# Moving the row-block loads of the front phase from the SP queue to the ACT queue, with the x prefetch and the first operand load re-placed on SP

A Trainium2 kernel in raw Bass, reviewed for correctness before it was run.

## The reference

~~~python
import numpy as np
import jax
import jax.numpy as jnp
def _softmax(x, axis=-1):
    return jax.nn.softmax(x, axis=axis)
def _gelu(x):
    return jax.nn.gelu(x, approximate=True)
def _silu(x):
    return jax.nn.silu(x)
def _sigmoid(x):
    return jax.nn.sigmoid(x)
def _layernorm(x, axis=-1, eps=1e-05):
    m = jnp.mean(x, axis=axis, keepdims=True)
    v = jnp.var(x, axis=axis, keepdims=True)
    return (x - m) / jnp.sqrt(v + eps)
def _scatter_add(tgt, idx, src, axis=0):
    return tgt.at[idx].add(src)
def _segment_sum(src, seg, n):
    return jax.ops.segment_sum(src, seg, n)
kernel_name = 'mk_vit_tower_d1_tok_img1024_r4_cdf952'
def setup_inputs(seed: int=0):
    np.random.seed(seed)
    _w = jnp.asarray
    def _rec_inputs():
        import jax
        import jax.numpy as jnp
        _rk = jax.random.key(seed)
        x = jax.random.uniform(jax.random.fold_in(_rk, 1), (16, 3, 256, 256), jnp.float32, 0.0, 1)
        return x
    x = _rec_inputs()
    def _L0_tok_setup():
        import jax, jax.numpy as jnp
        import numpy as np
        _GRAY_W = (0.2989, 0.587, 0.114)
        key = jax.random.key(seed)
        x = jax.random.uniform(key, (32, 3, 256, 256), dtype=jnp.float32)
        sx = jnp.array([[-3.0, 0.0, 3.0], [-10.0, 0.0, 10.0], [-3.0, 0.0, 3.0]], dtype=jnp.float32)
        scharr = jnp.stack([sx, sx.T])[:, None, :, :]
        return {'x': x, 'scharr': scharr}
    _L0_tok_all = _L0_tok_setup()
    _L0_tok_in = {k: v for k, v in _L0_tok_all.items() if k in ('scharr',)}
    del _L0_tok_all
    def _L0_attn_setup():
        import math
        import jax, jax.numpy as jnp
        import numpy as np
        D_MODEL = 256
        N_HEADS = 16
        D_K = D_MODEL // N_HEADS
        D_C = 64
        B, S = (2, 512)
        key = jax.random.key(seed)
        ks = jax.random.split(key, 7)
        sd = lambda fan_in: 1.0 / math.sqrt(fan_in)
        return {'x': jax.random.normal(ks[0], (B, S, D_MODEL), dtype=jnp.float32), 'W_dq': jax.random.uniform(ks[1], (D_MODEL, D_C), minval=-sd(D_MODEL), maxval=sd(D_MODEL), dtype=jnp.float32), 'W_uq': jax.random.uniform(ks[2], (D_C, N_HEADS * D_K), minval=-sd(D_C), maxval=sd(D_C), dtype=jnp.float32), 'W_dkv': jax.random.uniform(ks[3], (D_MODEL, D_C), minval=-sd(D_MODEL), maxval=sd(D_MODEL), dtype=jnp.float32), 'W_uk': jax.random.uniform(ks[4], (D_C, N_HEADS * D_K), minval=-sd(D_C), maxval=sd(D_C), dtype=jnp.float32), 'W_uv': jax.random.uniform(ks[5], (D_C, N_HEADS * D_K), minval=-sd(D_C), maxval=sd(D_C), dtype=jnp.float32), 'W_o': jax.random.uniform(ks[6], (N_HEADS * D_K, D_MODEL), minval=-sd(N_HEADS * D_K), maxval=sd(N_HEADS * D_K), dtype=jnp.float32)}
    _L0_attn_all = _L0_attn_setup()
    _L0_attn_in = {k: v for k, v in _L0_attn_all.items() if k in ('W_dq', 'W_uq', 'W_dkv', 'W_uk', 'W_uv', 'W_o')}
    del _L0_attn_all
    def _L0_ffn_setup():
        import jax, jax.numpy as jnp
        import numpy as np
        key = jax.random.key(seed)
        kx, kw = jax.random.split(key)
        x = jax.random.normal(kx, (32, 1024, 256), dtype=jnp.float32)
        weight = jax.random.normal(kw, (256, 256), dtype=jnp.float32) * 0.01
        return {'x': x, 'weight': weight}
    _L0_ffn_all = _L0_ffn_setup()
    _L0_ffn_in = {k: v for k, v in _L0_ffn_all.items() if k in ('weight',)}
    del _L0_ffn_all
    return {'x': x, 'L0_tok_scharr': _L0_tok_in['scharr'], 'L0_attn_W_dq': _L0_attn_in['W_dq'], 'L0_attn_W_uq': _L0_attn_in['W_uq'], 'L0_attn_W_dkv': _L0_attn_in['W_dkv'], 'L0_attn_W_uk': _L0_attn_in['W_uk'], 'L0_attn_W_uv': _L0_attn_in['W_uv'], 'L0_attn_W_o': _L0_attn_in['W_o'], 'L0_ffn_weight': _L0_ffn_in['weight']}
def reference(x, L0_tok_scharr, L0_attn_W_dq, L0_attn_W_uq, L0_attn_W_dkv, L0_attn_W_uk, L0_attn_W_uv, L0_attn_W_o, L0_ffn_weight):
    import jax
    import jax.numpy as jnp
    def _L0_tok_ref(x, scharr):
        import jax, jax.numpy as jnp
        import numpy as np
        _GRAY_W = (0.2989, 0.587, 0.114)
        w = jnp.asarray(_GRAY_W, dtype=x.dtype)
        gray = jnp.einsum('bchw,c->bhw', x, w)[:, None]
        edges = jax.lax.conv_general_dilated(gray, scharr, window_strides=(1, 1), padding='SAME', dimension_numbers=('NCHW', 'OIHW', 'NCHW'))
        abs_edges = jnp.sqrt(jnp.square(edges))
        edge = abs_edges.sum(axis=1) / 2
        return edge
    def _L0_attn_ref(x, W_dq, W_uq, W_dkv, W_uk, W_uv, W_o):
        import math
        import jax, jax.numpy as jnp
        import numpy as np
        D_MODEL = 256
        N_HEADS = 16
        D_K = D_MODEL // N_HEADS
        D_C = 64
        B, S = (2, 512)
        Bx, Sx, _ = x.shape
        c_q = x @ W_dq
        Q = (c_q @ W_uq).reshape(Bx, Sx, N_HEADS, D_K)
        c_kv = x @ W_dkv
        K = (c_kv @ W_uk).reshape(Bx, Sx, N_HEADS, D_K)
        V = (c_kv @ W_uv).reshape(Bx, Sx, N_HEADS, D_K)
        scores = jnp.einsum('bqhd,bkhd->bhqk', Q, K) / math.sqrt(D_K)
        causal = jnp.tril(jnp.ones((Sx, Sx), dtype=bool))
        scores = jnp.where(causal, scores, -jnp.inf)
        attn = jax.nn.softmax(scores, axis=-1)
        out = jnp.einsum('bhqk,bkhd->bqhd', attn, V).reshape(Bx, Sx, N_HEADS * D_K)
        return out @ W_o
    def _L0_ffn_ref(x, weight):
        import jax, jax.numpy as jnp
        import numpy as np
        b_weight = jnp.sign(weight)
        return jnp.einsum('bsi,oi->bso', x, b_weight)
    h = _L0_tok_ref(x, L0_tok_scharr)
    h = h + _L0_attn_ref(_layernorm(h, axis=-1), L0_attn_W_dq, L0_attn_W_uq, L0_attn_W_dkv, L0_attn_W_uk, L0_attn_W_uv, L0_attn_W_o)
    h = h + _L0_ffn_ref(_layernorm(h, axis=-1), L0_ffn_weight)
    return h
_drawn_inputs = setup_inputs
def setup_inputs(seed=0):
    import zlib
    import numpy as np
    out = dict(_drawn_inputs(seed))
    spreads = {}
    factors = {'L0_attn_W_dq': 8.0, 'L0_attn_W_uq': 8.0, 'L0_attn_W_uk': 8.0}
    for name, (base, spread) in spreads.items():
        noise = np.random.default_rng([zlib.crc32(name.encode()), seed]).standard_normal(out[name].shape)
        drawn = base * np.exp(spread * noise) if base else spread * noise
        out[name] = jnp.asarray(drawn.astype(out[name].dtype))
    for name, factor in factors.items():
        out[name] = (out[name] * factor).astype(out[name].dtype)
    return out
~~~

## The kernel before

This version passed the check below.

Parts that the change does not touch are left out, as marked.

~~~python
import concourse.bass as bass
from concourse import mybir
from contextlib import ExitStack
F32 = mybir.dt.float32
BF16 = mybir.dt.bfloat16
ALU = mybir.AluOpType
ACT = mybir.ActivationFunctionType
AX = mybir.AxisListType
P = 128
IMAGES = 16
CH = 3
S = 256
D = 256
T = S // P
DC = 64
H = 16
DK = D // H
GRAY = (0.2989, 0.587, 0.114)
EPS = 1e-5
TAPS = 3
FILTERS = 2
RB = 32
NB = S // RB
RI = RB + TAPS - 1
KC = TAPS * RI
W2 = D + 2
PARTS = 3
SLOTS = 2 * PARTS
SLOTS_OF_PART = (slice(0, 5, 4), slice(1, 6, 4), slice(2, 4))
PRODUCTS = 6
FROM_Q = ((0, 0), (1, 0), (0, 2))
FROM_K = ((4, 1), (4, 1), (3, 1))
KQ = PRODUCTS * DK
KM = KQ + PARTS
G = 4
NG = H // G
HALF = H // T
VW = 32
MASK = -3.0e38
SCALE = DK ** -0.5
def held(count):
    return max(count, 0) if isinstance(count, int) else count
class At:
    def __init__(self, j, u, off):
        self.n = 2 * j + (u + off)
        self.slot = (u + off) % 2
        self.turn = j + ((u + off) // 2 + 1)
        self.live = not isinstance(self.n, int) or 0 <= self.n < IMAGES
def steps(engine, step, ahead, behind, first=None, last=None):
    first = -ahead if first is None else first
    last = IMAGES - 1 + behind if last is None else last
    lo = (behind + 3) // 2 * 2
    hi = (IMAGES - ahead) // 2 * 2
    for k in range(first, lo):
        step(k // 2, k % 2)
    if last >= hi:
# ... lines 57 to 61 left out
def build(nc, x, scharr, w_dq, w_uq, w_dkv, w_uk, w_uv, w_o, w_ffn, out):
    gray_dram = nc.dram_tensor("gray_padded", [IMAGES, S + 2, W2], F32, kind="Internal").ap()
    parts_dram = nc.dram_tensor("qk_parts", [IMAGES, SLOTS, T, P, S], BF16, kind="Internal").ap()
    attn_dram = nc.dram_tensor("attn_scratch", [IMAGES, S, D], F32, kind="Internal").ap()
    with ExitStack() as ctx:
        def sb(name, shape, dt=F32):
            return ctx.enter_context(nc.sbuf_tensor(name, shape, dt))
        def sem(name):
            return ctx.enter_context(nc.semaphore(name))
# ... lines 71 to 74 left out
        cap_kq = sb("cap_kq", [P, P])
        band = sb("band", [P, FILTERS, RB])
        w_c = sb("w_c", [P, T, 2 * DC])
        w_q = sb("w_q", [P, T, DK, HALF])
# ... lines 79 to 84 left out
        bank = ctx.enter_context(nc.psum_tensor("bank", [P, 8, 512], F32))
        shared = sb("shared", [P, 8192])
        x_sb = shared[:, 0:2 * CH * T * D].rearrange("p (s c t w) -> p s c t w", s=2, c=CH, t=T)
        rows = shared[:, 4096:8192].rearrange("p (s b w) -> p s b w", s=2, b=NB)
        gray = sb("gray", [P, 2, T, W2])
        edge = sb("edge", [P, T, FILTERS, D])
        stats = sb("stats", [P, T, 6])
# ... lines 92 to 134 left out
        ps_z = [bank[:, b, :].rearrange("p (t d) -> p t d", t=T) for b in (6, 7)]
        taps = neg_max[:, :, :].rearrange("p t h -> p (t h)")[:, 0:FILTERS * TAPS] \
            .rearrange("p (f y) -> p f y", f=FILTERS)
        diag = v_now[:, 0, 0, :, :].rearrange("p h d -> p (h d)")[:, 0:TAPS * RB] \
            .rearrange("p (y m) -> p y m", y=TAPS)
        zeros = v_now[:, 0, 1, :, :].rearrange("p h d -> p (h d)")[0:IMAGES, 0:W2]
        raw_q = v_now[:, 1, 0, :, :].rearrange("p h d -> p (h d)")[:, 0:D]
        raw_k = v_now[:, 1, 0, :, :].rearrange("p h d -> p (h d)")[:, D:2 * D]
        raw_w = a_sb[:, 0, :, :]
        above = a_sb[:, 1, :, :]
        signs = a_t
        ps_w = bank[:, 7, :].rearrange("p (c o) -> p c o", c=T)
        taps_in = sem("taps_in")
        ffn_in = sem("ffn_in")
        up_in = sem("up_in")
        weights_in = sem("weights_in")
        zeroed = sem("zeroed")
        edges_out = sem("edges_out")
        cleared = sem("cleared")
        drawn = sem("drawn")
        padded = sem("padded")
        band_step = sem("band_step")
        band_ready = sem("band_ready")
        compared = sem("compared")
        signed = sem("signed")
        turned = sem("turned")
        up_ready = sem("up_ready")
        sign_ready = sem("sign_ready")
        ones_set = sem("ones_set")
        passed = [sem(f"passed{i}") for i in range(3)]
        x_in = [sem(f"x_in{i}") for i in range(2)]
        gray_out = [sem(f"gray_out{i}") for i in range(2)]
        rows_in = [sem(f"rows_in{i}") for i in range(2)]
        parts_out = [sem(f"parts_out{i}") for i in range(2)]
        bordered = sem("bordered")
        red_done = sem("red_done")
        green_done = sem("green_done")
        gray_done = sem("gray_done")
        filters_done = sem("filters_done")
        abs_done = sem("abs_done")
        h_done = sem("h_done")
        stats_done = sem("stats_done")
        mv_done = sem("mv_done")
        var_done = sem("var_done")
        std_done = sem("std_done")
        rstd_done = sem("rstd_done")
        xn_done = sem("xn_done")
        xt_done = sem("xt_done")
        xt_copied = sem("xt_copied")
        c_done = sem("c_done")
        c_copied = sem("c_copied")
        qk_done = sem("qk_done")
        v_done = sem("v_done")
        v_copied = sem("v_copied")
        part0_done = sem("part0_done")
        rest_done = sem("rest_done")
        part1_done = sem("part1_done")
# ... lines 192 to 211 left out
        attn_done = sem("attn_done")
        attn_out = sem("attn_out")
        a_in = [sem(f"a_in{s}") for s in range(2)]
        z_out = [sem(f"z_out{s}") for s in range(2)]
        at_done = sem("at_done")
        at_copied = sem("at_copied")
        proj_done = sem("proj_done")
        y_done = sem("y_done")
        stats2_done = sem("stats2_done")
        mv2_done = sem("mv2_done")
        var2_done = sem("var2_done")
        std2_done = sem("std2_done")
        rstd2_done = sem("rstd2_done")
        yn_done = sem("yn_done")
        yt_done = sem("yt_done")
        yt_copied = sem("yt_copied")
        ffn_done = sem("ffn_done")
        z_done = sem("z_done")
        block = ctx.enter_context(nc.Block())
        @block.sync
        def _(sp):
            def load_x(a):
                sp.dma_start(x_sb[:, a.slot, :, :, :],
                             x[bass.ds(a.n, 1)].rearrange("a c (t p) w -> p (a c) t w", p=P)
                             ).then_inc(x_in[a.slot], 16)
            def front(j, u):
                later, ahead, done = At(j, u, 4), At(j, u, 2), At(j, u, -3)
                first = isinstance(ahead.n, int) and ahead.n == 0
                if done.live:
                    sp.wait_ge(part2_done, done.n + 1)
                    sp.sem_inc(passed[0])
                    sp.dma_start(parts_dram[bass.ds(done.n, 1)].rearrange("a c t p s -> p (a c t) s"),
                                 parts[:, done.slot, :, :, :].rearrange("p c t s -> p (c t) s")
                                 ).then_inc(parts_out[done.slot], 16)
                if ahead.live:
                    image = ahead.n * ((S + 2) * W2)
                    starts = [image + dx if isinstance(image, int) else sp.snap(image + dx)
                              for dx in range(TAPS)]
                    sp.wait_ge(gray_done, ahead.n + 1)
                    sp.sem_inc(passed[0])
                    sp.dma_start(gray_dram[bass.ds(ahead.n, 1), 1:S + 1, :]
                                 .rearrange("a (t p) w -> p (a t) w", p=P),
                                 gray[:, ahead.slot, :, :]).then_inc(gray_out[ahead.slot], 16)
                    if later.live and not first:
                        load_x(later)
                    sp.wait_ge(filters_done, held(T * (ahead.n - 1)))
                    sp.sem_inc(passed[0])
                    sp.wait_ge(gray_out[ahead.slot], 16 * ahead.turn)
                    sp.sem_inc(passed[0])
                    if isinstance(ahead.n, int) and ahead.n < 2:
                        sp.wait_ge(edges_out, 32)
                        sp.wait_ge(padded, 3)
                    for dx in range(TAPS):
                        sp.dma_start(rows[dx * RI:(dx + 1) * RI, ahead.slot, :, :],
                                     bass.AP(gray_dram.tensor, starts[dx],
                                             [[W2, RI], [RB * W2, NB], [1, D]])
                                     ).then_inc(rows_in[ahead.slot], 16)
                if first:
                    load_x(later)
            block_of_slot = T * P * S
            def load_operands(a, hf):
                image = a.n * (SLOTS * block_of_slot)
                for st, pairs in ((q_st, FROM_Q), (k_st, FROM_K)):
                    for i, (first, stride) in enumerate(pairs):
                        start = image + (first * block_of_slot + hf * P * S)
                        start = start if isinstance(start, int) else sp.snap(start)
                        sp.dma_start(st[i * 2 * DK:(i + 1) * 2 * DK, a.slot, hf * HALF:(hf + 1) * HALF, :],
                                     bass.AP(parts_dram.tensor, start,
                                             [[stride * block_of_slot, 2], [HALF * S, DK], [1, HALF * S]])
                                     ).then_inc(st_in[a.slot][hf], 16)
            def rows_of_max(a, hf):
                sp.wait_ge(mt_copied, 2 * a.n + hf + 1)
                sp.sem_inc(passed[0])
                sp.dma_start(q_st[KQ:KM, a.slot, hf * HALF:(hf + 1) * HALF, :],
                             max_rows[:, :]).then_inc(row_in[hf], 16)
            def attention(j, u):
                ahead, here, done, past = At(j, u, 1), At(j, u, 0), At(j, u, -1), At(j, u, -2)
                if done.live:
                    rows_of_max(done, 1)
                if ahead.live and not (isinstance(ahead.n, int) and ahead.n < 1):
                    sp.wait_ge(k1_done, held(NG * (ahead.n - 2) + 2))
                    sp.sem_inc(passed[0])
                    load_operands(ahead, 0)
                if here.live:
                    rows_of_max(here, 0)
                if ahead.live and not (isinstance(ahead.n, int) and ahead.n < 1):
                    sp.wait_ge(k1_done, held(NG * (ahead.n - 1)))
                    sp.sem_inc(passed[0])
                    load_operands(ahead, 1)
                if past.live:
                    sp.wait_ge(attn_done, T * (past.n + 1))
                    sp.dma_start(attn_dram[bass.ds(past.n, 1)].rearrange("a (t p) d -> p (a t) d", p=P),
                                 attn[:, :, :]).then_inc(attn_out, 16)
            def tail(j, u):
                ahead, done = At(j, u, 2), At(j, u, -1)
                if ahead.live:
                    sp.wait_ge(at_done, held(ahead.n - 1))
                    if isinstance(ahead.n, int):
                        sp.wait_ge(attn_out, 16 * IMAGES if ahead.n >= 2 else 16 * (ahead.n + 3))
                    sp.dma_start(a_sb[:, ahead.slot, :, :],
                                 attn_dram[bass.ds(ahead.n, 1)].rearrange("a (t p) d -> p (a t) d", p=P)
                                 ).then_inc(a_in[ahead.slot], 16)
                if done.live:
                    sp.wait_ge(z_done, done.n + 1)
                    sp.dma_start(out[bass.ds(done.n, 1)].rearrange("a (t p) d -> p (a t) d", p=P),
                                 z[:, done.slot, :, :]).then_inc(z_out[done.slot], 16)
            LAST_X = IMAGES - 4
            load_x(At(0, 0, 0))
            load_x(At(0, 1, 0))
            sp.wait_ge(padded, 1)
            for dx in range(TAPS):
                sp.dma_start(taps[dx * RI:(dx + 1) * RI, :, :].unsqueeze(3),
                             bass.AP(scharr.tensor, scharr.offset + dx,
                                     [[0, RI], [TAPS * TAPS, FILTERS], [TAPS, TAPS], [1, 1]]),
                             allow_slow_non_contiguous=True).then_inc(taps_in, 16)
            sp.wait_ge(zeroed, 1)
            for row in (0, S + 1):
                sp.dma_start(gray_dram[:, row, :], zeros).then_inc(edges_out, 16)
            front(-1, 0)
            sp.dma_start(raw_q[0:DC, :], w_uq).then_inc(up_in, 16)
            sp.dma_start(raw_k[DC:2 * DC, :], w_uk).then_inc(up_in, 16)
            sp.dma_start(w_c[:, :, 0:DC], w_dq.rearrange("(t p) c -> p t c", p=P)).then_inc(weights_in, 16)
            sp.dma_start(w_c[:, :, DC:2 * DC], w_dkv.rearrange("(t p) c -> p t c", p=P)).then_inc(weights_in, 16)
            sp.dma_start(w_v[DC:2 * DC, :], w_uv).then_inc(weights_in, 16)
            sp.dma_start(raw_w, w_ffn.rearrange("(t p) i -> p t i", p=P)).then_inc(ffn_in, 16)
            sp.dma_start(w_out[:, :, :], w_o.rearrange("(t p) n -> p t n", p=P)).then_inc(weights_in, 16)
            steps(sp, front, 4, 3, first=-1, last=LAST_X)
            sp.wait_ge(parts_out[0], 16)
            load_operands(At(0, 0, 0), 0)
            load_operands(At(0, 0, 0), 1)
            for k in range(LAST_X + 1, IMAGES + 3):
                front(k // 2, k % 2)
            for s in range(2):
                sp.wait_ge(parts_out[s], 16 * IMAGES // 2)
            steps(sp, attention, 1, 2, first=0, last=IMAGES)
            for k in (-2, -1):
                tail(k // 2, k % 2)
            attention((IMAGES + 1) // 2, (IMAGES + 1) % 2)
            steps(sp, tail, 2, 1, first=0)
            sp.wait_ge(attn_out, 16 * IMAGES)
            for s in range(2):
                sp.wait_ge(z_out[s], 16 * IMAGES // 2)
        @block.gpsimd
        def _(pool):
            pool.memset(neg_max[:, :, :], 0.0).then_inc(padded, 1)
            for s in range(2):
                pool.wait_ge(padded, s + 1)
                pool.memset(rows[96:P, s, :, :], 0.0).then_inc(padded, 1)
            pool.wait_ge(padded, 3)
            pool.memset(v_now[:, 0, :, :, :], 0.0).then_inc(zeroed, 1)
            pool.memset(gray[:, :, :, 0:1], 0.0)
            pool.memset(gray[:, :, :, W2 - 1:W2], 0.0).then_inc(bordered, 1)
            pool.memset(ident[:, :], 0.0).then_inc(cleared, 1)
            pool.memset(ident_bf[:, :], 0.0).then_inc(cleared, 1)
# ... lines 366 to 368 left out
            pool.wait_ge(zeroed, 1)
            for dx in range(TAPS):
                if dx:
                    pool.wait_ge(drawn, dx)
                pool.affine_select(out=diag, in_=diag, compare_op=ALU.not_equal, fill=1.0,
                                   base=-dx * RI, pattern=[[-1, TAPS], [-1, RB]],
                                   channel_multiplier=1).then_inc(drawn, 1)
            pool.wait_ge(cleared, 5)
# ... lines 377 to 383 left out
            pool.affine_select(out=cap_kq[:, :], in_=cap_kq[:, :], compare_op=ALU.is_ge, fill=MASK,
                               base=0, pattern=[[1, P]], channel_multiplier=-1).then_inc(drawn, 1)
            pool.wait_ge(drawn, TAPS + 5)
            pool.memset(k_st[KQ:KM, :, :, :], 1.0).then_inc(ones_set, 1)
            pool.wait_ge(ones_set, 1)
            def front(j, u):
                done = At(j, u, -2)
                if done.live:
                    pool.wait_ge(part1_done, done.n + 1)
# ... lines 393 to 395 left out
            def cut_max(a, hf):
# ... lines 397 to 400 left out
                pool.wait_ge(mt_done, held(k - 1))
                pool.sem_inc(passed[1])
                pool.tensor_copy(max_parts[:, :, 0, :], neg_max[:, :, heads]).then_inc(cut[0], 1)
                pool.wait_ge(cut[0], k)
                pool.tensor_tensor(max_rest[:, :, :], neg_max[:, :, heads], max_parts[:, :, 0, :],
                                   ALU.subtract).then_inc(cut[1], 1)
                pool.wait_ge(cut[1], k)
                pool.sem_inc(passed[1])
                pool.tensor_copy(max_parts[:, :, 1, :], max_rest[:, :, :]).then_inc(cut[2], 1)
                pool.wait_ge(cut[2], k)
                pool.tensor_tensor(max_parts[:, :, 2, :], max_rest[:, :, :], max_parts[:, :, 1, :],
                                   ALU.subtract).then_inc(cut[3], 1)
            def attention(j, u):
                here, done = At(j, u, 0), At(j, u, -1)
                if done.live:
                    cut_max(done, 1)
                if here.live:
                    cut_max(here, 0)
                    pool.wait_ge(o_done, held(NG * (here.n - 1)))
                    pool.sem_inc(passed[1])
                    for t in range(T):
                        last = pool.tensor_copy(v_now[:, here.slot, t, :, 0:DK],
                                                v_all[:, bass.ds(here.n, 1), t, :]
                                                .rearrange("p a (h d) -> p (a h) d", d=DK))
                    last.then_inc(v_ready, 1)
            steps(pool, front, 0, 2)
            pool.wait_ge(band_ready, 1)
            pool.wait_ge(up_ready, 1)
            pool.wait_ge(edges_out, 32)
            pool.memset(v_now[:, :, :, :, DK:VW], 1.0).then_inc(ones_set, 1)
            pool.wait_ge(v_copied, IMAGES)
            pool.wait_ge(ones_set, 2)
            steps(pool, attention, 0, 1)
        @block.scalar
        def _(act):
            def front(j, u):
                ahead, here, done, past = At(j, u, 2), At(j, u, 0), At(j, u, -1), At(j, u, -2)
                if here.live:
                    for t in range(T):
                        act.wait_ge(filters_done, T * here.n + t + 1)
                        act.wait_ge(h_done, held(T * (here.n - 1) + t + 1))
                        nc.scalar.activation(edge[:, t, :, :], ps_edge[:, t, :, :], ACT.Abs).then_inc(abs_done, 1)
                if done.live:
                    act.wait_ge(xt_done, done.n + 1)
                    nc.scalar.copy(xn_t[:, :, :], ps_xt).then_inc(xt_copied, 1)
                if ahead.live:
                    act.wait_ge(x_in[ahead.slot], 16 * ahead.turn)
                    act.wait_ge(gray_out[ahead.slot], held(16 * (ahead.turn - 1)))
                    nc.scalar.activation(gray[:, ahead.slot, :, 1:D + 1], x_sb[:, ahead.slot, 0, :, :],
                                         ACT.Copy, scale=GRAY[0]).then_inc(red_done, 1)
                if here.live:
                    act.wait_ge(var_done, here.n + 1)
                    nc.scalar.activation(std[:, :], var[:, :], ACT.Sqrt).then_inc(std_done, 1)
                if past.live:
                    act.wait_ge(qk_done, past.n + 1)
                    act.wait_ge(parts_out[past.slot], held(16 * (past.turn - 1)))
                    nc.scalar.copy(parts[:, past.slot, SLOTS_OF_PART[0], :, :], ps_qk[:, :, :, :]
                                   ).then_inc(part0_done, 1)
                if done.live:
                    act.wait_ge(c_done, done.n + 1)
                    act.wait_ge(v_done, held(done.n - 1))
                    nc.scalar.copy(c_t[:, done.slot, :], ps_c).then_inc(c_copied, 1)
                if past.live:
                    act.wait_ge(v_done, past.n + 1)
                    nc.scalar.copy(v_all[:, bass.ds(past.n, 1), :, :].rearrange("p a t d -> p (a t) d"),
                                   ps_v).then_inc(v_copied, 1)
            def copy_max_rows(a, hf):
                act.wait_ge(mt_done, 2 * a.n + hf + 1)
                if hf:
                    act.wait_ge(row_in[0], 16 * (a.n + 1))
                else:
                    act.wait_ge(row_in[1], held(16 * a.n))
                nc.scalar.copy(max_rows[:, :], ps_mt[0:PARTS * HALF, 0:S]).then_inc(mt_copied, 1)
            def attention(j, u):
                here, done, past = At(j, u, 0), At(j, u, -1), At(j, u, -2)
                for g in range(NG):
                    at = NG * done.n + g
                    if done.live:
                        act.wait_ge(k0_done, at + 1)
                        act.wait_ge(o_done, held(at - NG + 1))
                        nc.scalar.activation(probs[:, g, :, 0:S], ps_k0, ACT.Exp,
                                             scale=SCALE).then_inc(exp0_done, 1)
                    if g == 0 and done.live:
                        copy_max_rows(done, 1)
                    if g == 2 and here.live:
                        copy_max_rows(here, 0)
                    if done.live:
                        act.wait_ge(capped, at + 1)
                        nc.scalar.activation(probs[:, g, :, S:S + P], ps_k1, ACT.Exp,
                                             scale=SCALE).then_inc(exp1_done, 1)
                    late = done if g >= 2 else past
                    if late.live:
                        lg = (g - 2) % NG
                        act.wait_ge(o_done, NG * late.n + lg + 1)
# ... lines 495 to 497 left out
            def tail(j, u):
                ahead, here, done = At(j, u, 1), At(j, u, 0), At(j, u, -1)
                if done.live:
                    act.wait_ge(yt_done, done.n + 1)
# ... lines 502 to 512 left out
            act.wait_ge(gray_done, IMAGES)
            act.wait_ge(filters_done, T * IMAGES)
            steps(act, attention, 0, 2)
            act.wait_ge(sign_ready, 1)
            steps(act, tail, 1, 1)
        @block.vector
        def _(dve):
# ... lines 520 to 522 left out
            def make_band():
                dve.wait_ge(taps_in, 3 * 16)
                dve.wait_ge(drawn, TAPS)
                done = 0
                for f in range(FILTERS):
                    nc.vector.tensor_scalar(band[:, f, :], diag[:, 0, :], taps[:, f, 0:1], None,
                                            ALU.mult).then_inc(band_step, 1)
                    done += 1
                    for dy in range(1, TAPS):
                        dve.wait_ge(band_step, done)
                        nc.vector.scalar_tensor_tensor(band[:, f, :], diag[:, dy, :], taps[:, f, dy:dy + 1],
# ... lines 534 to 551 left out
            def front(j, u):
                ahead, here, past = At(j, u, 2), At(j, u, 0), At(j, u, -2)
                if here.live:
                    for t in range(T):
                        dve.wait_ge(abs_done, T * here.n + t + 1)
                        nc.vector.tensor_tensor(
                            h_all[:, bass.ds(here.n, 1), t, :].rearrange("p a d -> p (a d)"),
                            edge[:, t, 0, :], edge[:, t, 1, :], ALU.add).then_inc(h_done, 1)
                    for t in range(T):
                        dve.wait_ge(h_done, T * here.n + t + 1)
                        dve.sem_inc(passed[2])
                        nc.vector.bn_stats(stats[:, t, :], h_all[:, bass.ds(here.n, 1), t, :]
                                           .rearrange("p a d -> p (a d)")).then_inc(stats_done, 1)
                    for t in range(T):
                        dve.wait_ge(stats_done, T * here.n + t + 1)
                        dve.sem_inc(passed[2])
                        nc.vector.bn_aggr(mv[:, t, :], stats[:, t, :]).then_inc(mv_done, 1)
                    dve.wait_ge(mv_done, T * (here.n + 1))
# ... lines 570 to 578 left out
                if here.live:
# ... lines 580 to 583 left out
                    for t in range(T):
                        nc.vector.tensor_scalar(xn[:, t, :], h_all[:, bass.ds(here.n, 1), t, :]
                                                .rearrange("p a d -> p (a d)"),
                                                mv[:, t, 0:1], rstd[:, t:t + 1],
# ... lines 588 to 606 left out
            def attention(j, u):
                here, done, past = At(j, u, 0), At(j, u, -1), At(j, u, -2)
                for g in range(NG):
                    at = NG * here.n + g
                    heads = slice(g * G, (g + 1) * G)
                    if g == 3 and past.live:
                        normalize(past, 0)
                    if here.live:
# ... lines 615 to 623 left out
                    if done.live:
                        dve.wait_ge(k1_done, NG * done.n + g + 1)
                        nc.vector.tensor_tensor(ps_k1, ps_k1,
                                                cap_kq[:, :].unsqueeze(1).to_broadcast([P, G, P]),
                                                ALU.min).then_inc(capped, 1)
                    if g == 3 and past.live:
                        normalize(past, 1)
            def tail(j, u):
                here, done = At(j, u, 0), At(j, u, -1)
                if here.live:
                    dve.wait_ge(proj_done, here.n + 1)
                    dve.wait_ge(z_done, held(here.n - 1))
                    nc.vector.tensor_tensor(y[:, here.slot, :, :], ps_y[here.slot],
                                            h_all[:, bass.ds(here.n, 1), :, :]
                                            .rearrange("p a t d -> p (a t) d"), ALU.add).then_inc(y_done, 1)
                    dve.wait_ge(y_done, here.n + 1)
                    dve.sem_inc(passed[2])
                    for t in range(T):
                        nc.vector.bn_stats(stats[:, t, :], y[:, here.slot, t, :]).then_inc(stats2_done, 1)
                    for t in range(T):
                        dve.wait_ge(stats2_done, T * here.n + t + 1)
                        dve.sem_inc(passed[2])
                        nc.vector.bn_aggr(mv[:, t, :], stats[:, t, :]).then_inc(mv2_done, 1)
                    dve.wait_ge(mv2_done, T * (here.n + 1))
# ... lines 648 to 656 left out
                if done.live:
                    dve.wait_ge(ffn_done, done.n + 1)
                    dve.wait_ge(z_out[done.slot], held(16 * (done.turn - 1)))
                    nc.vector.tensor_tensor(z[:, done.slot, :, :], ps_z[done.slot],
                                            y[:, done.slot, :, :], ALU.add).then_inc(z_done, 1)
            def front_step(j, u):
                front(j, u)
                if isinstance(j, int) and 2 * j + u == -2:
                    make_band()
                if isinstance(j, int) and 2 * j + u == -1:
                    make_weights()
            steps(dve, front_step, 2, 2)
            dve.wait_ge(drawn, TAPS + 5)
            steps(dve, attention, 0, 2)
            steps(dve, tail, 0, 1)
        @block.tensor
        def _(pe):
            def turn(dst, src, done):
                for c in range(T):
                    for t in range(T):
                        last = nc.tensor.transpose(dst[:, c, t * P:(t + 1) * P],
                                                   src[:, t, c * P:(c + 1) * P], ident[:, :])
                last.then_inc(done, 1)
            def filters(here, t):
                for f in range(FILTERS):
                    for b in range(P // RB):
                        last = nc.tensor.matmul(ps_edge[b * RB:(b + 1) * RB, t, f, :], band[:, f, :],
                                                rows[:, here.slot, t * (P // RB) + b, :],
                                                start=True, stop=True)
                last.then_inc(filters_done, 1)
            def front(j, u):
                here, done, past = At(j, u, 0), At(j, u, -1), At(j, u, -2)
                if here.live:
                    pe.wait_ge(rows_in[here.slot], 3 * 16 * here.turn)
                    for t in range(T):
                        pe.wait_ge(abs_done, held(T * (here.n - 1) + t + 1))
                        filters(here, t)
                if done.live:
                    pe.wait_ge(xn_done, T * (done.n + 1))
                    pe.wait_ge(xt_copied, held(done.n))
                    turn(ps_xt, xn, xt_done)
                if past.live:
                    pe.wait_ge(c_copied, past.n + 1)
                    pe.wait_ge(rest_done, held(past.n))
                    for i, w in enumerate((w_q, w_k)):
                        for t in range(T):
                            last = nc.tensor.matmul(ps_qk[:, i, t, :],
                                                    w[:, t, :, :].rearrange("p d h -> p (d h)"),
                                                    c_t[:, past.slot, :], start=True, stop=True)
                    last.then_inc(qk_done, 1)
                if done.live:
                    pe.wait_ge(xt_copied, done.n + 1)
                    for c in range(T):
                        last = nc.tensor.matmul(ps_c, w_c[:, c, :], xn_t[:, c, :],
                                                start=(c == 0), stop=(c == T - 1))
                    last.then_inc(c_done, 1)
                if past.live:
                    pe.wait_ge(v_copied, held(past.n))
                    for t in range(T):
                        last = nc.tensor.matmul(ps_v[:, t, :], c_t[:, past.slot, t * P:(t + 1) * P], w_v[:, :],
                                                start=True, stop=True)
                    last.then_inc(v_done, 1)
            two = G // 2
            def hi_scores(a, g):
# ... lines 721 to 723 left out
                if g % 2 == 0:
                    pe.wait_ge(st_in[a.slot][g // 2], PRODUCTS * 16 * a.turn)
                pe.wait_ge(max_hi_done, held(at))
                for b in range(2):
                    for i in range(two):
                        hh = g * G + b * two + i
                        nc.tensor.matmul(ps_hi[:, b * two + i, :], q[:, hh, P:S], k[:, hh, :],
                                         start=(i == 0), stop=False, skip_group_check=True)
                    last = nc.tensor.matmul(ps_hi[:, b * two:(b + 1) * two, P:S], ident_bf[:, :],
                                            mask_qk[:, 0:two, :], start=False, stop=True,
                                            skip_group_check=True)
                last.then_inc(hi_done, 1)
            def lo_scores(a, g):
# ... lines 737 to 739 left out
                for i in range(G):
                    hh = g * G + i
                    nc.tensor.matmul(ps_lo[:, i, :], q[:, hh, 0:P], k[:, hh, 0:P],
                                     start=(i == 0), stop=False, skip_group_check=True)
                nc.tensor.matmul(ps_lo[:, :, :], ident_bf[:, :], mask_qk[:, :, :], start=False, stop=True,
                                 skip_group_check=True).then_inc(lo_done, 1)
            def key_scores(a, g):
# ... lines 747 to 752 left out
                for b in range(2):
                    for i in range(two):
                        hh = g * G + b * two + i
                        nc.tensor.matmul(ps_k0[:, b * two + i, :], k[:, hh, 0:P], q[:, hh, :],
                                         start=(i == 0), stop=False, skip_group_check=True)
                    last = nc.tensor.matmul(ps_k0[:, b * two:(b + 1) * two, 0:P], ident_bf[:, :],
# ... lines 759 to 794 left out
            def attention(j, u):
                here, done, past = At(j, u, 0), At(j, u, -1), At(j, u, -2)
                for g in range(NG):
# ... lines 798 to 813 left out
                    if g == 2 and past.live:
                        pe.wait_ge(mt_copied, 2 * (past.n + 2) + 1 if here.live else 2 * IMAGES)
                        pe.wait_ge(attn_done, held(T * past.n))
                        pe.wait_ge(o_copied, NG * (past.n + 1))
# ... lines 818 to 824 left out
            def tail(j, u):
# ... lines 826 to 834 left out
                if ahead.live:
                    pe.wait_ge(a_in[ahead.slot], 16 * ahead.turn)
                    pe.wait_ge(at_copied, held(ahead.n - 1))
                    turn(ps_at[ahead.slot], a_sb[:, ahead.slot, :, :], at_done)
                if done.live:
# ... lines 840 to 843 left out
                    product(ps_z[done.slot], yn_t, w_sign, ffn_done)
            pe.wait_ge(drawn, TAPS + 5)
            pe.wait_ge(band_ready, 1)
            pe.wait_ge(compared, 2)
# ... lines 848 to 863 left out
_INS = ['x', 'L0_tok_scharr', 'L0_attn_W_dq', 'L0_attn_W_uq', 'L0_attn_W_dkv', 'L0_attn_W_uk',
        'L0_attn_W_uv', 'L0_attn_W_o', 'L0_ffn_weight']
def kernel(**inputs):
# ... lines 867 to 872 left out
    for name in _INS:
        a = _np.ascontiguousarray(inputs[name])
        arrays[f"in_{name}"] = a
        args.append(nc.dram_tensor(f"in_{name}", a.shape, _mybir.dt.from_np(a.dtype), kind="ExternalInput").ap())
    out = nc.dram_tensor("out_dram", (IMAGES, S, D), F32, kind="ExternalOutput").ap()
# ... lines 878 to 881 left out
~~~

## The change

The three shifted loads that build `rows` from `gray_dram` leave the SP stream and are issued by ACT at the end of each front step, through a new helper `load_rows`. SP then no longer stalls on its own `gray_out` write or on `filters_done`, so it can write gray, prefetch x two images further and store the query/key parts sooner. ACT has already met most of the needed conditions by that point in its step. The first operand load now follows step `IMAGES - 3`, once the write of the last gray image has been issued.

~~~diff
--- before.py
+++ after.py
@@ -160,9 +160,9 @@
         turned = sem("turned")
         up_ready = sem("up_ready")
         sign_ready = sem("sign_ready")
         ones_set = sem("ones_set")
-        passed = [sem(f"passed{i}") for i in range(3)]
+        passed = [sem(f"passed{i}") for i in range(4)]
         x_in = [sem(f"x_in{i}") for i in range(2)]
         gray_out = [sem(f"gray_out{i}") for i in range(2)]
         rows_in = [sem(f"rows_in{i}") for i in range(2)]
         parts_out = [sem(f"parts_out{i}") for i in range(2)]
@@ -235,39 +235,21 @@
                              x[bass.ds(a.n, 1)].rearrange("a c (t p) w -> p (a c) t w", p=P)
                              ).then_inc(x_in[a.slot], 16)
             def front(j, u):
                 later, ahead, done = At(j, u, 4), At(j, u, 2), At(j, u, -3)
-                first = isinstance(ahead.n, int) and ahead.n == 0
                 if done.live:
                     sp.wait_ge(part2_done, done.n + 1)
                     sp.sem_inc(passed[0])
                     sp.dma_start(parts_dram[bass.ds(done.n, 1)].rearrange("a c t p s -> p (a c t) s"),
                                  parts[:, done.slot, :, :, :].rearrange("p c t s -> p (c t) s")
                                  ).then_inc(parts_out[done.slot], 16)
                 if ahead.live:
-                    image = ahead.n * ((S + 2) * W2)
-                    starts = [image + dx if isinstance(image, int) else sp.snap(image + dx)
-                              for dx in range(TAPS)]
                     sp.wait_ge(gray_done, ahead.n + 1)
                     sp.sem_inc(passed[0])
                     sp.dma_start(gray_dram[bass.ds(ahead.n, 1), 1:S + 1, :]
                                  .rearrange("a (t p) w -> p (a t) w", p=P),
                                  gray[:, ahead.slot, :, :]).then_inc(gray_out[ahead.slot], 16)
-                    if later.live and not first:
-                        load_x(later)
-                    sp.wait_ge(filters_done, held(T * (ahead.n - 1)))
-                    sp.sem_inc(passed[0])
-                    sp.wait_ge(gray_out[ahead.slot], 16 * ahead.turn)
-                    sp.sem_inc(passed[0])
-                    if isinstance(ahead.n, int) and ahead.n < 2:
-                        sp.wait_ge(edges_out, 32)
-                        sp.wait_ge(padded, 3)
-                    for dx in range(TAPS):
-                        sp.dma_start(rows[dx * RI:(dx + 1) * RI, ahead.slot, :, :],
-                                     bass.AP(gray_dram.tensor, starts[dx],
-                                             [[W2, RI], [RB * W2, NB], [1, D]])
-                                     ).then_inc(rows_in[ahead.slot], 16)
-                if first:
+                if later.live:
                     load_x(later)
             block_of_slot = T * P * S
             def load_operands(a, hf):
                 image = a.n * (SLOTS * block_of_slot)
@@ -314,9 +296,9 @@
                 if done.live:
                     sp.wait_ge(z_done, done.n + 1)
                     sp.dma_start(out[bass.ds(done.n, 1)].rearrange("a (t p) d -> p (a t) d", p=P),
                                  z[:, done.slot, :, :]).then_inc(z_out[done.slot], 16)
-            LAST_X = IMAGES - 4
+            LAST_X = IMAGES - 3
             load_x(At(0, 0, 0))
             load_x(At(0, 1, 0))
             sp.wait_ge(padded, 1)
             for dx in range(TAPS):
@@ -432,8 +414,24 @@
             pool.wait_ge(ones_set, 2)
             steps(pool, attention, 0, 1)
         @block.scalar
         def _(act):
+            def load_rows(a):
+                image = a.n * ((S + 2) * W2)
+                starts = [image + dx if isinstance(image, int) else act.snap(image + dx)
+                          for dx in range(TAPS)]
+                act.wait_ge(filters_done, held(T * (a.n - 1)))
+                act.sem_inc(passed[3])
+                act.wait_ge(gray_out[a.slot], 16 * a.turn)
+                act.sem_inc(passed[3])
+                if isinstance(a.n, int) and a.n < 2:
+                    act.wait_ge(edges_out, 32)
+                    act.wait_ge(padded, 3)
+                for dx in range(TAPS):
+                    act.dma_start(rows[dx * RI:(dx + 1) * RI, a.slot, :, :],
+                                  bass.AP(gray_dram.tensor, starts[dx],
+                                          [[W2, RI], [RB * W2, NB], [1, D]])
+                                  ).then_inc(rows_in[a.slot], 16)
             def front(j, u):
                 ahead, here, done, past = At(j, u, 2), At(j, u, 0), At(j, u, -1), At(j, u, -2)
                 if here.live:
                     for t in range(T):
@@ -463,8 +461,12 @@
                 if past.live:
                     act.wait_ge(v_done, past.n + 1)
                     nc.scalar.copy(v_all[:, bass.ds(past.n, 1), :, :].rearrange("p a t d -> p (a t) d"),
                                    ps_v).then_inc(v_copied, 1)
+                if ahead.live and not (isinstance(ahead.n, int) and ahead.n == 0):
+                    if isinstance(ahead.n, int) and ahead.n == 1:
+                        load_rows(At(0, 0, 0))
+                    load_rows(ahead)
             def copy_max_rows(a, hf):
                 act.wait_ge(mt_done, 2 * a.n + hf + 1)
                 if hf:
                     act.wait_ge(row_in[0], 16 * (a.n + 1))
~~~

## The check

The check is the build for the chip, then a run in the instruction-level simulator with its race detector on. The run must end, and the outputs must be finite and agree with the reference within bounds. The ways it can end:

A. it passes
B. a data race: two accesses to the same memory (SBUF, PSUM or DRAM) that nothing orders, a PSUM bank conflict among them
C. a semaphore race: a wait that different increments can meet, or an increment or clear that is not ordered with a wait and can change what the wait sees
D. deadlock or hang: instructions wait on each other for ever, whether the build finds the cycle, the simulator stops, or the run times out
E. NaN or inf turns up in an output or on the way
F. wrong values: finite, but they differ from the reference by more than the check allows
G. a read of memory that was never written or still holds another tile's data, or an access out of bounds
H. the build refuses the kernel: no space, an operand or instruction that the hardware rules do not allow, or a check of the builder such as low-precision accumulation
I. the chip stops the program with an error

## The review, before the run

**`rows`, written by ACT DMAs, read by PE.** ACT step k loads image k+2. `act.wait_ge(filters_done, held(T * (a.n - 1)))` demands 2(k+1), so images 0..k are filtered and the slot of image k is free. ACT already waited for that count at the top of the step, for the Abs of image k. PE waits `rows_in[here.slot]` for `3 * 16 * here.turn`, the full count of three DMAs. The next set on that slot is issued only after PE has consumed the last one, so increments of two images cannot mix. The Pool memset of `rows[96:P]` overlaps partitions 96–101; `act.wait_ge(padded, 3)` orders it for images 0 and 1.

**`gray_dram`, written by SP, read by ACT DMAs.** `act.wait_ge(gray_out[a.slot], 16 * a.turn)` is the full completion count. The next `gray_out` on the slot (image n+2) needs `gray_done`. That needs ACT's red pass of step n, which follows ACT's wait for image n at the end of step n-2, so the wait cannot be met by a later image. The zero rows are covered by `edges_out` 32. The last element read is 33·258 + 7·32·258 + 255 + 2 = 66563, inside 66564.

**Trip coverage.** ACT's front reads `ahead` at +2, and its reach of two steps each way gives steps -2..17. Step -2 is skipped, step -1 loads images 0 and 1, and steps 0..13 load 2..15. `At(0, 0, 0)` has slot 0 and turn 1; `ahead` at step -1 has slot 1 and turn 1. Each image is loaded once.

**Deadlock, the least trusted place.** At the end of step k ACT blocks until SP writes gray k+2.
- SP first needs `part2_done` for image k-3. Its chain runs through PE, ACT, DVE and Pool work of step k-1, where ACT's part copy precedes that step's row load.
- `gray_done` k+3 needs the red pass, issued earlier in this same ACT step, and Abs of image k, earlier still.
- PE in step k uses rows loaded at the end of ACT step k-2.
- At start, `gray_done` 2 comes from DVE `front(-1)`, before `make_weights`. The band before it needs only `taps_in` and `drawn`, and neither needs rows.
- Delaying image 0 to step -1 lets the red pass of image 1 go first.

No cycle closes.

**`x_sb`.** SP loads image k+4 into the slot of image k+2 after `gray_done` k+3. At step -2, `load_x` of image 2 follows `gray_done` 1. The last x load is at step 11.

**SP's lost waits.** Weight loads used to follow `edges_out` 32 and `padded` 3. `zeroed` 1, which SP still waits for, already implies `padded` 3. `zeros` lies in slot 0, t=1 of `v_now`, while `raw_q` and `raw_k` lie in slot 1, so the loads touch different bytes.

**`LAST_X`.** Operands now load after step 13 instead of 12. `gray_done` 16 implies ACT reached step 13, hence `filters_done` 28 and completion of gray 14's write. This is stronger than the old 26 and `gray_out` wait, so any hidden aliasing of `q_st` is no worse ordered. Steps 14..18 remain for the parts. `parts_out[0]` at 16 is image 0's count; image 2's copy waited for it on ACT.

**Reuse of `shared`.** ACT's attention still follows `gray_done` 16 and `filters_done` 32, which cover every x and row load.

**Build.** ACT is a hardware-DGE queue, as the Trainium skill's page on DMA bandwidth and descriptors says. No DMA casts. The change adds one semaphore and three snapped addresses per symbolic step; SP used the same form. The register budget on ACT cannot be seen and is the remaining build risk.

**Numerics.** Bytes, access patterns and arithmetic are unchanged.

A 88%, B 4%, C 2%, D 3%, E 0.5%, F 0.5%, G 0.5%, H 1%, I 0.5%

Forecast: A.

## The result

The version passed the check.

## Which parts matter

Each of these was run through the same check:

- the change without its part at lines 164 to 164 (from `passed = [sem(f"passed{i}") for i in range(3)]`) of the kernel before: was refused by the build ("IndexError: list index out of range /   line 514, in _: steps(act, front, 2, 2) /   line 55, in steps: step(k // 2, k % 2)")
- the change without its part at lines 436 to 467 (from `def front(j, u):`) of the kernel before: deadlocked ("DeadlockException: Deadlock detected! / simulate(): machine quiescent with 9 timeline(s) still parked — deadlock: /   core 0 I-1524: parked on SemWait { wait: SyncWait { sync_type: semaphore, id: 134, ant_name: Some("abs_done"), wait_mode: sem_ge_imm, wait_value: Some(1), wait_reg: None }, receive_overhead_ns: 7 }")

## Why

**The change as a whole.** The version passed. The change moves the three loads of `rows` from SP to ACT, so two kinds of order had to survive: the order that SP's own stream used to give, and the absence of a cycle in ACT's stream.

**The cycle that could have closed.** `load_rows(ahead)` makes ACT wait for `act.wait_ge(gray_out[a.slot], 16 * a.turn)`. SP raises that count only after `sp.wait_ge(gray_done, ahead.n + 1)`. That gray image starts with ACT's own red pass, which ends in `.then_inc(red_done, 1)`. The calls stand at the end of ACT's `front`, after the red pass of the same `ahead`, so the producer precedes the waiter in code order. Had the calls been placed above the red pass, ACT would have waited for its own later instruction (not run).

The rest of ACT's step also comes first: Abs, `xn_t`, `std`, part 0, `c_t` and `v_all`. DVE, PE and Pool can therefore finish the step that SP needs. PE's step k reads rows that were loaded at the end of ACT's step k-2, or of step -1 for image 0.

**What the reduced runs show.**
- Without the ACT part, nobody loads `rows`. The run deadlocked, and the one printed waiter wants `abs_done` to reach 1.
- In code order, PE stops first at image 0 on `pe.wait_ge(rows_in[here.slot], 3 * 16 * here.turn)`. ACT then cannot meet `filters_done` 1, so it issues no Abs, and DVE waits for `abs_done` 1 at image 0. PE's own wait for that value lies in its step 1, which it never reaches. Only one of the nine parked timelines is printed, so the other links are read from the code.
- Without the widened `passed` list, the build stops with "IndexError: list index out of range" under `steps(act, front, 2, 2)`. ACT uses `passed[3]`, and a list of three has no such entry.

**Reuse of `rows`.** `act.wait_ge(filters_done, held(T * (a.n - 1)))` means that images up to a.n-2 have been filtered, which frees the slot. For image 2 the count is 2. From image 2 on, ACT's Abs waits at the top of the same step already reach that count, so this wait repeats an order that ACT's own stream gives. PE waits for all 48 increments of each image. The next set on that slot starts only after PE has consumed the last, so increments of two images do not mix.

**DRAM rows.** The gray write and its readers are now issued by two engines, and the full `gray_out` count orders them. The zero rows are separate DMAs, and `act.wait_ge(edges_out, 32)` went to ACT with the loads. Left behind on SP, after the gray write, that wait by itself would not have ordered ACT's first reads of those rows after the writes (not run). The `padded` wait only repeats an order. SP waits for `zeroed` before its first gray write, and Pool signals `zeroed` only after `padded` 3.

**Coverage.** ACT's steps run from -2 to 17. Step -2 is skipped, step -1 loads images 0 and 1, and steps 0 to 13 load images 2 to 15.

**SP.** `load_x(later)` follows `gray_done` for the image that held that x slot. `x_sb` takes columns 0 to 3071 of `shared` and `rows` takes 4096 to 8191, so they do not overlap.

**Not settled.** `LAST_X = IMAGES - 4` together with the new placement was not run, so it is unknown whether the new value is needed. No run isolates a single wait in `load_rows`. The allocation of `q_st` and `k_st` is among the lines left out. No timing is shown, so the gain is unknown.

## On a chip

A simulator pass leaves open whether ACT's new waits and DMA issues cost more time than SP's freed stream saves; no run shown times it. That SP and ACT may both issue hardware-generated DMAs, and that only the full count on `gray_out` and `rows_in` orders the data, rests on the Trainium skill's page "DMA: Bandwidth & Descriptors"; the code waits for those full counts.

## The review in hindsight

The forecast was right. The deciding step was the deadlock walk: "`gray_done` k+3 needs the red pass, issued earlier in this same ACT step, and Abs of image k, earlier still." It placed the new wait behind its own producer in ACT's code order. The run without the ACT part does not test that order; its one printed waiter lies downstream of `rows`, which nobody loads there.

There is one small flaw. The review says that the red pass of image n+2 "follows ACT's wait for image n at the end of step n-2". For image 0 that is not so: step -2 is skipped and `load_rows(At(0, 0, 0))` runs at the end of step -1. The conclusion still holds, because the red pass of image 2 belongs to step 0.

The review credited `padded` with ordering the memset without noting that `gray_out` already implies it. It left ACT's register budget open as a build risk, and the build accepted the kernel.

## What to carry to other kernels

When a DMA moves to another engine's queue, list every wait that stood before it on the old queue and check that each one moves along or is implied by a wait that the new queue makes before the DMA. Then check that the receiving engine issues its own share of the data before the new wait in code order, since an in-order stream cannot reach a producer behind its own wait. Check the first and last trips by hand, and that any list indexed per engine has grown with the new user: the short `passed` list here was refused by the build.
